# Transformer block with softcap attention, linear attention and routed experts

A Trainium2 kernel in raw Bass, and a series of changes to it. Each change is traced through the code, then its result is given.

`softcap_attention` runs eight head pairs of forty steps, each step one key tile against one query block. The tensor engine issues scores two steps ahead into `scores`, the scalar engine applies the tanh and the exponential, gpsimd masks diagonal tiles, and the tensor engine adds the weighted values in `o_ps`. During pair `p` the one bank `proj_ps` also carries the projections of pair `p + 1` and the output projections of pair `p - 1`. The vector engine splits each projection of pair `p + 1` into a float32r high part and a rest in buffers indexed `1 - a`, and the DMAs of `double_queries` copy query rows into the other half of the partitions. Every engine runs its own stream, and counting semaphores order them.

## The inputs

The reference program's inputs, by name, type and shape:

~~~text
L0_attn_a_x: float32 [1, 2048, 128]
L0_attn_a_w_qkv: float32 [128, 3072]
L0_attn_a_w_gates: float32 [128, 16]
L0_attn_a_w_out: float32 [1024, 128]
L0_attn_b_wq_w: float32 [128, 128]
L0_attn_b_wq_b: float32 [128]
L0_attn_b_wk_w: float32 [128, 128]
L0_attn_b_wk_b: float32 [128]
L0_attn_b_wv_w: float32 [128, 128]
L0_attn_b_wv_b: float32 [128]
L0_attn_b_wo_w: float32 [128, 128]
L0_attn_b_wo_b: float32 [128]
L0_ffn_Wg_s: float32 [256, 128]
L0_ffn_Wu_s: float32 [256, 128]
L0_ffn_Wd_s: float32 [128, 256]
L0_ffn_Wg: float32 [8, 256, 128]
L0_ffn_Wu: float32 [8, 256, 128]
L0_ffn_Wd: float32 [8, 128, 256]
L0_ffn_Wr: float32 [8, 128]
L0_ffn_rb: float32 [8]
~~~

## The kernel

This version passes the check below. Parts that the changes do not touch are left out, as marked.

~~~python
from contextlib import ExitStack
import concourse.bass as bass
from concourse import mybir
F32 = mybir.dt.float32
F32R = mybir.dt.float32r
ACT = mybir.ActivationFunctionType
ALU = mybir.AluOpType
AX = mybir.AxisListType
P = 128
T = 2048
BLK = 512
NB = T // BLK
NT = T // P
EPS = 1e-5
H = 16
DH = 64
PAIRS = H // 2
SOFTCAP = 50.0
KT_PER_BLK = BLK // P
def spread(full, diagonal):
    n, out = len(full) + len(diagonal), []
    ends = [-(-(i + 1) * n // len(diagonal)) - 1 for i in range(len(diagonal))]
    full, diagonal = iter(full), iter(diagonal)
    for i in range(n):
        out.append(next(diagonal) if i in ends else next(full))
    return out
def steps_of_a_pair():
    full = lambda qb: [(qb, j) for j in range(KT_PER_BLK * qb)]
    diagonal = lambda qb: [(qb, KT_PER_BLK * qb + i) for i in range(KT_PER_BLK)]
    steps = []
    for qb in range(1, NB - 1):
        steps += spread(full(qb), diagonal(qb))
    a, b = diagonal(NB - 1), diagonal(0)
    return steps + spread(full(NB - 1), [a[0], b[0], a[1], a[2], b[1], a[3]]) + b[2:]
STEPS = steps_of_a_pair()
NS = len(STEPS)
PLACE = {qb: (qb - 1) % NB for qb in range(NB)}
DIAG = [j >= KT_PER_BLK * qb for qb, j in STEPS]
ND = sum(DIAG)
LAST = [max(n for n in range(NS) if STEPS[n][0] == qb) for qb in range(NB)]
assert sorted(range(NB), key=lambda qb: LAST[qb]) == sorted(range(NB), key=lambda qb: PLACE[qb])
UNITS = 2 * NB
RING = 4
def blk(b, n=BLK):
    return slice(b * n, (b + 1) * n)
class Semaphores:
    def __init__(self, nc, ctx):
        self.nc, self.ctx, self.of = nc, ctx, {}
    def __call__(self, part, name):
        if (part, name) not in self.of:
            self.of[part, name] = self.ctx.enter_context(self.nc.semaphore(f"{part}_{name}"))
        return self.of[part, name]
    def clear(self, *parts):
        with self.nc.Block() as block:
            @block.gpsimd
            def _(pool):
                for (part, _), semaphore in self.of.items():
                    if part in parts:
                        pool.sem_clear(semaphore)
def wait(eng, semaphore, value):
    if not isinstance(value, int) or value > 0:
        eng.wait_ge(semaphore, value)
def layer_norm(nc, sems, x, xn, x_hi, x_lo, name, parts=True):
    Q = P // NB
    with ExitStack() as ctx:
        sb = lambda n, s, d=F32: ctx.enter_context(nc.sbuf_tensor(f"{name}_{n}", s, d))
# ... lines 67 to 74 left out
        mean = ctx.enter_context(nc.psum_tensor(f"{name}_mean", [P, NB, BLK], F32))
        var = ctx.enter_context(nc.psum_tensor(f"{name}_var", [P, BLK], F32))
        spread = ctx.enter_context(nc.psum_tensor(f"{name}_spread", [P, NB - 1, BLK], F32))
# ... lines 78 to 82 left out
        def _(pool):
            nc.gpsimd.memset(mean_of[:], 1.0 / P).then_inc(const_ready, 1)
            nc.gpsimd.memset(eps[:], EPS).then_inc(const_ready, 1)
            nc.gpsimd.memset(pick[:], 0.0).then_inc(zero_ready, 1)
            pool.wait_ge(zero_ready, 1)
            for b in range(NB):
                nc.gpsimd.memset(pick[b * Q:b * Q + 1, b], 1.0).then_inc(const_ready, 1)
        @block.tensor
        def _(pe):
            pe.wait_ge(const_ready, 2)
            for b in range(NB):
                nc.tensor.matmul(mean[:, b], mean_of[:], x[:, blk(b)], start=True, stop=True).then_inc(mean_ready, 1)
            pe.wait_ge(squared_ready, NB)
            for b in range(NB):
                nc.tensor.matmul(var[b * Q:(b + 1) * Q], mean_of[:, 0:Q], squared[:, blk(b)], start=True, stop=True).then_inc(var_ready, 1)
            pe.wait_ge(const_ready, 2 + NB)
            pe.wait_ge(rstd_ready, 1)
            for b in range(NB):
                if b == NB - 1:
                    pe.wait_ge(xn_ready, 1)
                nc.tensor.matmul(spread[:, b % (NB - 1)], pick[:, b], rstd[:], start=True, stop=True).then_inc(spread_ready, 1)
        @block.scalar
        def _(act):
            act.wait_ge(const_ready, 2)
            for b in range(NB):
                act.wait_ge(centred_ready, b + 1)
                nc.scalar.activation(squared[:, blk(b)], centred[:, blk(b)], ACT.Square).then_inc(squared_ready, 1)
            act.wait_ge(var_ready, NB)
            nc.scalar.activation(std[:], var[:], ACT.Sqrt, bias=eps[:, 0:1]).then_inc(std_ready, 1)
            for b in range(NB if parts else 0):
                act.wait_ge(xn_ready, b + 1)
                nc.scalar.copy(x_hi[:, blk(b)], xn[:, blk(b)]).then_inc(hi_ready, 1)
        @block.vector
        def _(dve):
            for b in range(NB):
                dve.wait_ge(mean_ready, b + 1)
                nc.vector.tensor_tensor(centred[:, blk(b)], x[:, blk(b)], mean[:, b], ALU.subtract).then_inc(centred_ready, 1)
            dve.wait_ge(std_ready, 1)
            nc.vector.reciprocal(rstd[:], std[:]).then_inc(rstd_ready, 1)
# ... lines 122 to 130 left out
def values_and_gates(nc, sems, xn, x_hi, x_lo, w_qkv, w_gates, v_dram, gate_dram):
    VD = H * DH
    HALF = VD // 2
    RV = 4
    NPS = 6
    with ExitStack() as ctx:
        sb = lambda n, s, d=F32: ctx.enter_context(nc.sbuf_tensor(f"vg_{n}", s, d))
# ... lines 138 to 144 left out
        v_ps = ctx.enter_context(nc.psum_tensor("vg_v_ps", [P, NPS, BLK], F32))
        g_ps = ctx.enter_context(nc.psum_tensor("vg_g_ps", [H, 2, BLK], F32))
# ... lines 147 to 152 left out
        def _(sp):
            sp.dma_start(wv[:], w_qkv[:, 2 * VD:3 * VD]).then_inc(w_loaded, 16)
            sp.dma_start(wg[:], w_gates).then_inc(wg_loaded, 16)
            for t in range(NT):
# ... lines 157 to 166 left out
        def _(pe):
            pe.wait_ge(split_ready, 1)
            for t in range(NT):
                for half in range(2):
                    n = 2 * t + half
                    if n >= NPS:
                        pe.wait_ge(v_copied_act if half == 0 else v_copied_dve, (n - NPS) // 2 + 1)
                    out, cols = v_ps[:, n % NPS], blk(half, HALF)
                    nc.tensor.matmul(out, x_hi[:, blk(t, P)], wv_hi[:, cols], start=True, stop=False)
# ... lines 176 to 183 left out
        def _(act):
            for t in range(NT):
                act.wait_ge(v_computed, 2 * t + 1)
                if t >= RV:
                    act.wait_ge(v_stored[t % RV], 16 * (t // RV))
                nc.scalar.copy(v_tile[:, t % RV, 0:HALF], v_ps[:, (2 * t) % NPS]).then_inc(v_copied_act, 1)
            for b in range(NB):
                act.wait_ge(g_computed, b + 1)
                nc.scalar.activation(gate[:, blk(b)], g_ps[:, b % 2], ACT.Sigmoid).then_inc(g_ready, 1)
        @block.vector
        def _(dve):
            dve.wait_ge(w_loaded, 16)
            nc.vector.tensor_copy(wv_hi[:], wv[:]).then_inc(hi_ready, 1)
            dve.wait_ge(hi_ready, 1)
            nc.vector.tensor_tensor(wv_lo[:], wv[:], wv_hi[:].bitcast(F32), ALU.subtract).then_inc(split_ready, 1)
            for t in range(NT):
                dve.wait_ge(v_computed, 2 * t + 2)
                if t >= RV:
                    dve.wait_ge(v_stored[t % RV], 16 * (t // RV))
                nc.vector.tensor_copy(v_tile[:, t % RV, HALF:VD], v_ps[:, (2 * t + 1) % NPS]).then_inc(v_copied_dve, 1)
def softcap_attention(nc, sems, x, x_hi, x_lo, w_qkv, w_out, v_dram, gate_dram, den_dram, factor_dram):
    WQK = 2 * P
    PROJ_AT = {4 + 3 * u: u for u in range(UNITS)}
    OUT_LAG, DEN_LAG, DEN_COPY_LAG = 2, 2, 3
    SPLIT_AT, FACTOR_AT = 2, 9
    NORM_AT = {17 + 2 * b: b for b in range(NB)}
    Y_AT = {19 + 2 * b: b for b in range(NB)}
    NW = 2
    with ExitStack() as ctx:
        sb = lambda n, s, d=F32: ctx.enter_context(nc.sbuf_tensor(f"at_{n}", s, d))
        psum = lambda n, s: ctx.enter_context(nc.psum_tensor(f"at_{n}", s, F32))
        sem = lambda n: sems("at", n)
        w_y = sb("w_y", [P, P])
        w_raw = sb("w_raw", [P, WQK])
        w_hi = sb("w_hi", [P, WQK], F32R)
        w_lo = sb("w_lo", [P, WQK], F32R)
        q_hi = [[sb(f"q_hi{a}{h}", [P, T], F32R) for h in range(2)] for a in range(2)]
        q_lo = [[sb(f"q_lo{a}{h}", [P, T], F32R) for h in range(2)] for a in range(2)]
        k_hl = [[sb(f"k_hl{a}{h}", [P, T], F32R) for h in range(2)] for a in range(2)]
        v = [sb(f"v{a}", [P, NT, P]) for a in range(2)]
        capped = sb("capped", [P, 2, 2, BLK])
# ... lines 225 to 234 left out
        factor = sb("factor", [P, 2 * T // P])
        scores = psum("scores", [P, 2, 2, BLK])
        o_ps = psum("o_ps", [P, 2, BLK])
        proj_ps = psum("proj_ps", [P, BLK])
        den_ps = psum("den_ps", [2 * 32, BLK])
        init_ready = sem("init_ready")
        w_loaded, w_hi_ready, w_split = sem("w_loaded"), sem("w_hi_ready"), sem("w_split")
        proj_computed, proj_hi_ready, proj_ready = sem("proj_computed"), sem("proj_hi_ready"), sem("proj_ready")
        v_loaded, q_doubled = sem("v_loaded"), sem("q_doubled")
# ... lines 244 to 251 left out
        def run_pairs(eng, pair):
            pair(0, 0, False)
            pair(1, 1, False)
            with eng.Fori(1, PAIRS // 2 - 1) as i:
                pair(i * 2, 0, False)
                pair(i * 2 + 1, 1, False)
            pair(PAIRS - 2, 0, False)
            pair(PAIRS - 1, 1, True)
        def rows_of(h):
            return slice(h * DH, (h + 1) * DH)
        def is_first(p):
            return isinstance(p, int) and p == 0
        def due(p, a, n, lag):
            for qb in sorted(range(NB), key=lambda qb: PLACE[qb]):
                if LAST[qb] + lag == n and not (isinstance(p, int) and p == PAIRS):
                    yield p, a, qb
                if LAST[qb] + lag - NS == n and not is_first(p):
                    yield p - 1, 1 - a, qb
        def queries(n):
            qb, j = STEPS[n]
            first = max(qb * BLK, j * P)
            return first, (qb + 1) * BLK - first, first - qb * BLK
        @block.sync
        def _(sp):
            def load_weights(p):
                for which in range(2):
                    sp.dma_start(w_raw[:, blk(which, P)], w_qkv[:, bass.ds(p * P + which * H * DH, P)]).then_inc(w_loaded, 16)
            def double_queries(a):
                for q in (q_hi[a], q_lo[a]):
                    for h in range(2):
                        sp.dma_start(q[h][rows_of(1 - h), :].bitcast(F32), q[h][rows_of(h), :].bitcast(F32)).then_inc(q_doubled, 16)
            def load_values(p, a):
                sp.dma_start(v[a][:], v_dram[bass.ds(p, 1)].rearrange("a p t d -> (a p) t d")).then_inc(v_loaded, 16)
            def factors(p, before):
                for stored in den_stored:
                    sp.wait_ge(stored, p * (16 * NB // 2))
                shape = dict(c=2 * T // P)
                sp.dma_start(den_r[:], den_dram[bass.ds(before, 1), 1:3].rearrange("a h (p c) -> (a h p) c", **shape)).then_inc(den_loaded, 16)
                sp.dma_start(gate_r[:], gate_dram[bass.ds(before, 1)].rearrange("a h (p c) -> (a h p) c", **shape)).then_inc(den_loaded, 16)
                wait(sp, y_computed, (p - 1) * NB)
                sp.dma_start(w_y[:], w_out[bass.ds(before * P, P)]).then_inc(w_y_loaded, 16)
                sp.wait_ge(factor_ready, p)
                sp.dma_start(factor_dram.rearrange("h (p c) -> (h p) c", **shape), factor[:]).then_inc(factor_stored, 16)
                sp.wait_ge(factor_stored, p * 16)
                for h in range(2):
                    sp.dma_start(factor_b[h * DH:(h + 1) * DH, :], factor_dram[h:h + 1].broadcast_to([DH, T])).then_inc(factor_loaded, 16)
            def store_denominators(p, qb):
                sp.wait_ge(den_copied, p * NB + PLACE[qb] + 1)
                buffer = PLACE[qb] % 2
                sp.dma_start(den_dram[bass.ds(p, 1), 1:3, blk(qb)].rearrange("a h t -> (a h) t"),
                             den_row[0:33:32, buffer]).then_inc(den_stored[buffer], 16)
            def pair(p, a, last):
                before = p - 1
                if not last:
                    sp.wait_ge(w_split, p + 1)
                    load_weights(p + 1)
                    wait(sp, pv_done, p * NS)
                    sp.wait_ge(v_loaded, p * 16 + 16)
                    load_values(p + 1, 1 - a)
                if not is_first(p):
                    store_denominators(before, 0)
                    factors(p, before)
                if not last:
                    sp.wait_ge(proj_ready, p * UNITS + UNITS + NB)
                    double_queries(1 - a)
                for qb in range(1, NB):
                    store_denominators(p, qb)
            load_weights(0)
            load_values(0, 0)
            sp.wait_ge(proj_ready, NB)
            double_queries(0)
            run_pairs(sp, pair)
            store_denominators(PAIRS - 1, 0)
            factors(PAIRS, PAIRS - 1)
            sp.wait_ge(factor_stored, 16 * PAIRS)
            for stored in den_stored:
                sp.wait_ge(stored, 16 * NB // 2 * PAIRS)
        @block.tensor
        def _(pe):
            def scores_of(g, a, n):
                first, width, _ = queries(n)
                wait(pe, tanh_done, g - 1)
                for h in range(2):
                    keys = k_hl[a][h][:, blk(STEPS[n][1], P)]
                    out = scores[:, n % 2, h, 0:width]
                    nc.tensor.matmul(out, keys, q_hi[a][h][:, first:first + width], start=True, stop=False)
                    last = nc.tensor.matmul(out, keys, q_lo[a][h][:, first:first + width], start=False, stop=True)
                last.then_inc(scores_ready, 1)
            def outputs_of(p, g, a, n):
                qb, j = STEPS[n]
                _, width, at = queries(n)
                if DIAG[n]:
                    pe.wait_ge(masked, p * ND + sum(DIAG[:n]) + 1)
                else:
                    pe.wait_ge(exp_done, g + 1)
                bank = PLACE[qb] % 2
                if j == 0:
                    wait(pe, out_copied, p * NB + PLACE[qb] - 1)
                for h in range(2):
                    last = nc.tensor.matmul(o_ps[h * DH:(h + 1) * DH, bank, at:BLK], v[a][:, j, h * DH:(h + 1) * DH],
                                            probs[:, n % RING, h, 0:width], start=(j == 0), stop=(n == LAST[qb]),
                                            skip_group_check=True)
                last.then_inc(pv_done, 1)
            def project(u, out):
                w, b = u // NB, u % NB
                cols, xs = blk(w, P), blk(b)
                nc.tensor.matmul(out, w_hi[:, cols], x_hi[:, xs], start=True, stop=False)
                nc.tensor.matmul(out, w_hi[:, cols], x_lo[:, xs], start=False, stop=False)
                nc.tensor.matmul(out, w_lo[:, cols], x_hi[:, xs], start=False, stop=True).then_inc(proj_computed, 1)
            def denominators(p, a, qb):
                pe.wait_ge(summed, p * NS + LAST[qb] + 1)
                wait(pe, den_copied, p * NB + PLACE[qb])
                for h in range(2):
                    last = nc.tensor.matmul(den_ps[h * 32:(h + 1) * 32], ones[:], psums[PLACE[qb] % 2][:, h], start=True, stop=True)
                last.then_inc(den_computed, 1)
            def output_projection(p, b, last):
                if not last:
                    pe.wait_ge(proj_ready, (p + 1) * UNITS + sum(at <= n_of_y[b] for at in PROJ_AT))
                wait(pe, y_added, (p - 1) * NB + b)
                if b == 0:
                    pe.wait_ge(w_y_loaded, p * 16)
                pe.wait_ge(normed, (p - 1) * NB + b + 1)
                nc.tensor.matmul(proj_ps[:], w_y[:], factor_b[:, blk(b)], start=True, stop=True).then_inc(y_computed, 1)
            n_of_y = {b: n for n, b in Y_AT.items()}
            def pair(p, a, last):
                for n in range(NS):
                    g = p * NS + n
                    if n + 2 < NS:
                        scores_of(g + 2, a, n + 2)
                    elif not last:
                        if n + 2 == NS:
                            pe.wait_ge(proj_ready, (p + 2) * UNITS)
                            pe.wait_ge(q_doubled, (p + 2) * 64)
                            pe.wait_ge(v_loaded, (p + 2) * 16)
                        scores_of(g + 2, 1 - a, n + 2 - NS)
                    if n in PROJ_AT and not last:
                        if n == min(PROJ_AT):
                            pe.wait_ge(w_split, p + 2)
                        wait(pe, proj_ready, (p + 1) * UNITS + PROJ_AT[n])
                        wait(pe, y_added, (p - 1) * NB + sum(at < n for at in Y_AT))
                        project(PROJ_AT[n], proj_ps[:])
                    if n in Y_AT and not is_first(p):
                        output_projection(p, Y_AT[n], last)
                    for block_done in due(p, a, n, DEN_LAG):
                        denominators(*block_done)
                    if n > 0:
                        outputs_of(p, g - 1, a, n - 1)
                    elif not is_first(p):
                        outputs_of(p - 1, g - 1, 1 - a, NS - 1)
            pe.wait_ge(init_ready, 2)
            pe.wait_ge(w_split, 1)
            for u in range(UNITS):
                wait(pe, proj_ready, u - 3)
                project(u, scores[:, u // 2 % 2, u % 2])
            pe.wait_ge(proj_ready, UNITS)
            pe.wait_ge(q_doubled, 64)
            pe.wait_ge(v_loaded, 16)
            scores_of(0, 0, 0)
            scores_of(1, 0, 1)
            run_pairs(pe, pair)
            outputs_of(PAIRS - 1, PAIRS * NS - 1, 1, NS - 1)
            for n in range(NS):
                for block_done in due(PAIRS, 0, n, DEN_LAG):
                    denominators(*block_done)
            for b in range(NB):
                output_projection(PAIRS, b, True)
        @block.scalar
        def _(act):
            def tanh(g, n):
                width = queries(n)[1]
                act.wait_ge(scores_ready, g + 1)
                wait(act, exp_done, g - 1)
                nc.scalar.activation(capped[:, n % 2, :, 0:width], scores[:, n % 2, :, 0:width], ACT.Tanh,
                                     scale=DH ** -0.5 / SOFTCAP).then_inc(tanh_done, 1)
            def exp(g, n):
                width = queries(n)[1]
                act.wait_ge(tanh_done, g + 1)
                wait(act, pv_done, g + 1 - RING)
                wait(act, summed, g + 1 - RING)
                nc.scalar.activation(probs[:, n % RING, :, 0:width], capped[:, n % 2, :, 0:width], ACT.Exp,
                                     scale=SOFTCAP).then_inc(exp_done, 1)
            def pair(p, a, last):
                for n in range(NS):
                    g = p * NS + n
                    if not (last and n == NS - 1):
                        tanh(g + 1, (n + 1) % NS)
                    exp(g, n)
            for u in range(UNITS):
                act.wait_ge(proj_computed, u + 1)
                w, b = u // NB, u % NB
                for h in range(2):
                    leading = nc.scalar.copy((q_hi, k_hl)[w][0][h][rows_of(h), blk(b)], scores[rows_of(h), u // 2 % 2, u % 2])
                leading.then_inc(proj_hi_ready, 1)
            act.wait_ge(scores_ready, 1)
            width = queries(0)[1]
            nc.scalar.activation(capped[:, 0, :, 0:width], scores[:, 0, :, 0:width], ACT.Tanh,
                                 scale=DH ** -0.5 / SOFTCAP).then_inc(tanh_done, 1)
            run_pairs(act, pair)
        @block.gpsimd
        def _(pool):
            def mask(p, g, n):
                pool.wait_ge(exp_done, g + 1)
                tile = probs[:, n % RING, :, 0:P]
                nc.gpsimd.tensor_tensor(tile, tile, causal[:], ALU.mult).then_inc(masked, 1)
            def normalise(p, a, b):
# ... lines 457 to 460 left out
                nc.gpsimd.tensor_tensor(part, out_t[1 - a][:, blk(b)], part, ALU.mult).then_inc(normed, 1)
            def pair(p, a, last):
                for n in range(NS):
                    if DIAG[n]:
                        mask(p, p * NS + n, n)
                    if n in NORM_AT and not is_first(p):
                        normalise(p, a, NORM_AT[n])
            nc.gpsimd.memset(ones[:], 1.0).then_inc(init_ready, 1)
            nc.gpsimd.memset(causal[:], 1.0).then_inc(init_ready, 1)
# ... lines 470 to 477 left out
        def _(dve):
            def sum_probs(p, g, n):
                qb, j = STEPS[n]
                _, width, at = queries(n)
                if DIAG[n]:
                    dve.wait_ge(masked, p * ND + sum(DIAG[:n]) + 1)
                else:
                    dve.wait_ge(exp_done, g + 1)
                new, total = probs[:, n % RING, :, 0:width], psums[PLACE[qb] % 2][:, :, at:BLK]
                if j == 0:
                    wait(dve, den_computed, p * NB + PLACE[qb] - 1)
                    nc.vector.tensor_copy(total, new).then_inc(summed, 1)
                else:
                    dve.wait_ge(summed, g)
                    nc.vector.tensor_tensor(total, total, new, ALU.add).then_inc(summed, 1)
            def split_weights(p):
                dve.wait_ge(w_loaded, p * (16 * NW) + 16 * NW)
                wait(dve, proj_computed, p * UNITS)
                nc.vector.tensor_copy(w_hi[:], w_raw[:]).then_inc(w_hi_ready, 1)
                dve.wait_ge(w_hi_ready, p + 1)
                nc.vector.tensor_tensor(w_lo[:], w_raw[:], w_hi[:].bitcast(F32), ALU.subtract).then_inc(w_split, 1)
            def split_projection(count, a, u, out, by_act=False):
                w, b = u // NB, u % NB
                hi = [(q_hi, k_hl)[w][a][h][rows_of(h), blk(b)] for h in range(2)]
                lo = [q_lo[a][h][rows_of(h), blk(b)] if w == 0 else k_hl[a][h][rows_of(1 - h), blk(b)] for h in range(2)]
                if not by_act:
                    dve.wait_ge(proj_computed, count + 1)
                    for h in range(2):
                        leading = nc.vector.tensor_copy(hi[h], out[rows_of(h)])
                    leading.then_inc(proj_hi_ready, 1)
                dve.wait_ge(proj_hi_ready, count + 1)
                for h in range(2):
                    rest = nc.vector.tensor_tensor(lo[h], out[rows_of(h)], hi[h].bitcast(F32), ALU.subtract)
                rest.then_inc(proj_ready, 1)
            def copy_outputs(p, a, qb):
                dve.wait_ge(pv_done, p * NS + LAST[qb] + 1)
                if PLACE[qb] == 0:
                    wait(dve, normed, (p - 1) * NB)
                nc.vector.tensor_copy(out_t[a][:, blk(qb)], o_ps[:, PLACE[qb] % 2]).then_inc(out_copied, 1)
            def copy_denominators(p, a, qb):
                place = PLACE[qb]
                dve.wait_ge(den_computed, p * NB + place + 1)
                wait(dve, den_stored[place % 2], (p * (NB // 2) + place // 2) * 16)
                nc.vector.tensor_copy(den_row[:, place % 2], den_ps[:]).then_inc(den_copied, 1)
            def add_outputs(p, b):
                dve.wait_ge(y_computed, (p - 1) * NB + b + 1)
                nc.vector.tensor_tensor(x[:, blk(b)], x[:, blk(b)], proj_ps[:], ALU.add).then_inc(y_added, 1)
            def factors(p):
                dve.wait_ge(den_loaded, p * 32)
                nc.vector.reciprocal(rden[:], den_r[:]).then_inc(rden_ready, 1)
                dve.wait_ge(rden_ready, p)
                wait(dve, factor_stored, (p - 1) * 16)
                nc.vector.tensor_tensor(factor[:], rden[:], gate_r[:], ALU.mult).then_inc(factor_ready, 1)
            def pair(p, a, last):
                for n in range(NS):
                    sum_probs(p, p * NS + n, n)
                    if not last:
                        if n == SPLIT_AT:
                            split_weights(p + 1)
                        if n in PROJ_AT:
                            if n == min(PROJ_AT):
                                wait(dve, scores_ready, p * NS)
                            split_projection((p + 1) * UNITS + PROJ_AT[n], 1 - a, PROJ_AT[n], proj_ps[:])
                    if n == FACTOR_AT and not is_first(p):
                        factors(p)
# ... lines 543 to 559 left out
ROUTED = 8
EXPERTS = 1 + ROUTED
TOP_K = 2
HID = 256
CHUNKS = HID // P
UPB = EXPERTS * CHUNKS
RH = 6
RG = 3
LEAD = 3
def load_experts(nc, sems, wg_t, wu_t, wd_t, wgu_hi, wgu_lo, wd_hi, wd_lo):
    R = 3
    with ExitStack() as ctx:
        sem = lambda n: sems("le", n)
        wgu = ctx.enter_context(nc.sbuf_tensor("le_wgu", [P, R, 2, HID], F32))
        wd = ctx.enter_context(nc.sbuf_tensor("le_wd", [P, R, CHUNKS, P], F32))
# ... lines 575 to 578 left out
        def _(sp):
            for e in range(EXPERTS):
                if e >= R:
                    sp.wait_ge(split, 2 * (e - R + 1))
                r = e % R
                sp.dma_start(wgu[:, r, 0], wg_t[e]).then_inc(loaded[r], 16)
                sp.dma_start(wgu[:, r, 1], wu_t[e]).then_inc(loaded[r], 16)
                sp.dma_start(wd[:, r], wd_t[e].rearrange("(c i) h -> i c h", c=CHUNKS)).then_inc(loaded[r], 16)
        @block.vector
        def _(dve):
            for e in range(EXPERTS):
                r = e % R
                dve.wait_ge(loaded[r], 48 * (e // R + 1))
                nc.vector.tensor_copy(wgu_hi[:, e], wgu[:, r]).then_inc(hi_ready, 1)
                nc.vector.tensor_copy(wd_hi[:, e], wd[:, r]).then_inc(hi_ready, 1)
                dve.wait_ge(hi_ready, 2 * e + 1)
                nc.vector.tensor_tensor(wgu_lo[:, e], wgu[:, r], wgu_hi[:, e].bitcast(F32), ALU.subtract).then_inc(split, 1)
                dve.wait_ge(hi_ready, 2 * e + 2)
                nc.vector.tensor_tensor(wd_lo[:, e], wd[:, r], wd_hi[:, e].bitcast(F32), ALU.subtract).then_inc(split, 1)
def route(nc, sems, xn, wr_t, rb, cw_dram, name):
    with ExitStack() as ctx:
        sb = lambda n, s, d=F32: ctx.enter_context(nc.sbuf_tensor(f"{name}_{n}", s, d))
        sem = lambda n: sems("rt", n)
        E = ROUTED
# ... lines 603 to 614 left out
        logits_ps = ctx.enter_context(nc.psum_tensor(f"{name}_logits_ps", [P, NT, E], F32))
        cw_ps = ctx.enter_context(nc.psum_tensor(f"{name}_cw_ps", [E * NT, P], F32))
# ... lines 617 to 621 left out
        def _(sp):
            sp.dma_start(wr[:], wr_t).then_inc(loaded, 16)
            sp.dma_start(bias[:], rb.unsqueeze(0).broadcast_to([P, E])).then_inc(loaded, 16)
            sp.wait_ge(const_ready, 2)
            sp.dma_start(cw_dram[0].rearrange("(p c) -> p c", p=NT), ones[0:NT, :]).then_inc(stored, 16)
            sp.wait_ge(cw_copied, 1)
            sp.dma_start(cw_dram[1:].rearrange("e (t k) -> (e t) k", k=P), cw_t[:]).then_inc(stored, 16)
            sp.wait_ge(stored, 32)
        @block.gpsimd
        def _(pool):
            nc.gpsimd.memset(before[:], 1.0).then_inc(const_ready, 1)
            nc.gpsimd.memset(ones[:], 1.0).then_inc(const_ready, 1)
            pool.wait_ge(const_ready, 2)
            nc.gpsimd.affine_select(out=before[:], in_=before[:], pattern=[[1, E], [-1, E]], compare_op=ALU.is_gt, fill=0.0,
                                    base=0, channel_multiplier=0).then_inc(before_ready, 1)
            nc.gpsimd.affine_select(out=ident[:], in_=ones[:], pattern=[[1, P]], compare_op=ALU.is_equal, fill=0.0,
                                    base=0, channel_multiplier=-1).then_inc(ident_ready, 1)
        @block.tensor
        def _(pe):
            pe.wait_ge(loaded, 32)
            for t in range(NT):
                mm = nc.tensor.matmul(logits_ps[:, t], xn[:, blk(t, P)], wr[:], start=True, stop=True)
            mm.then_inc(logits_computed, 1)
            pe.wait_ge(ident_ready, 1)
            pe.wait_ge(cw_ready, 1)
            nc.tensor.transpose(cw_ps[:], cw[:].rearrange("p e t -> p (e t)"), ident[:]).then_inc(cw_turned, 1)
        @block.scalar
        def _(act):
            act.wait_ge(logits_ready, 1)
            nc.scalar.activation(probs[:], logits[:], ACT.Sigmoid).then_inc(probs_ready, 1)
# ... lines 652 to 672 left out
def experts(nc, sems, x, x_hi, x_lo, wgu_hi, wgu_lo, wd_hi, wd_lo, cw_dram, name):
    with ExitStack() as ctx:
        sb = lambda n, s, d=F32: ctx.enter_context(nc.sbuf_tensor(f"{name}_{n}", s, d))
# ... lines 676 to 682 left out
        gate_ps = ctx.enter_context(nc.psum_tensor(f"{name}_gate_ps", [P, RG, BLK], F32))
        up_ps = ctx.enter_context(nc.psum_tensor(f"{name}_up_ps", [P, RG, BLK], F32))
        down_ps = ctx.enter_context(nc.psum_tensor(f"{name}_down_ps", [P, 1, BLK], F32))
# ... lines 686 to 695 left out
        def _(sp):
            def load(b, e):
                sp.dma_start(cw[:, e], cw_dram[e:e + 1, bass.ds(b * BLK, BLK)].broadcast_to([P, BLK])).then_inc(cw_loaded[e], 16)
            for e in range(EXPERTS):
                load(0, e)
            with sp.Fori(0, NB - 1) as b:
                for e in range(EXPERTS):
                    sp.wait_ge(scaled, b * EXPERTS + e + 1)
                    load(b + 1, e)
        @block.tensor
        def _(pe):
            def gate_up(b, i):
# ... lines 708 to 710 left out
                for which, out, ready in ((0, gate_ps, gate_ready), (1, up_ps, up_ready)):
# ... lines 712 to 714 left out
                    nc.tensor.matmul(out, hi, xs_lo, start=False, stop=False)
                    nc.tensor.matmul(out, lo, xs_hi, start=False, stop=True).then_inc(ready, 1)
            def down(b, e):
                wait(pe, scaled, b * EXPERTS + e)
# ... lines 719 to 726 left out
                mm.then_inc(down_ready, 1)
            def body(b, first, last):
                for i in range(UPB):
                    if i + LEAD < UPB:
# ... lines 731 to 739 left out
        def _(act):
            def silu_of(b, i):
                wait(act, gate_ready, b * UPB + i + 1)
                wait(act, hid_ready, b * UPB + i - RG + 1)
                nc.scalar.activation(silu[:, i % RG], gate_ps[:, i % RG], ACT.Silu).then_inc(silu_ready, 1)
            def body(b, first, last):
                for i in range(UPB):
                    if i + 1 < UPB:
                        silu_of(b, i + 1)
                    elif not last:
                        silu_of(b + 1, 0)
                    wait(act, hid_ready, b * UPB + i + 1)
                    wait(act, down_ready, b * EXPERTS + (i - RH) // CHUNKS + 1)
                    nc.scalar.copy(hid_hi[:, i % RH], hid[:, i % RG]).then_inc(hi_ready, 1)
            silu_of(0, 0)
            run_blocks(act, body)
        @block.vector
        def _(dve):
# ... lines 758 to 763 left out
            def scale(b, e):
# ... lines 765 to 767 left out
                nc.vector.tensor_tensor(weighted[:, e % RG], cw[:, e], down_ps[:, 0], ALU.mult).then_inc(scaled, 1)
            def body(b, first, last):
                for i in range(UPB):
                    if i + 1 < UPB:
# ... lines 772 to 775 left out
                    wait(dve, down_ready, b * EXPERTS + (i - RH) // CHUNKS + 1)
                    nc.vector.tensor_tensor(hid_lo[:, i % RH], hid[:, i % RG], hid_hi[:, i % RH].bitcast(F32), ALU.subtract).then_inc(lo_ready, 1)
                    if i % CHUNKS == 0 and i:
                        scale(b, i // CHUNKS - 1)
# ... lines 780 to 786 left out
        def _(pool):
            for b in range(NB):
                for e in range(EXPERTS):
                    xs = x[:, blk(b)]
                    pool.wait_ge(scaled, b * EXPERTS + e + 1)
                    wait(pool, added, b * EXPERTS + e)
                    nc.gpsimd.tensor_tensor(xs, xs, weighted[:, e % RG], ALU.add).then_inc(added, 1)
HB = 16
DB = P // HB
PAD = 32
GROUPS = HB * PAD // P
PER_G = HB // GROUPS
STACK = 4
def linear_attention(nc, sems, x, xn, wq_t, wk_t, wv_t, wo_t, bq, bq_groups, bk, bk_groups, bv, bo):
    with ExitStack() as ctx:
        sb_in = lambda c, n, s, d=F32: c.enter_context(nc.sbuf_tensor(f"la_{n}", s, d))
        sb = lambda n, s, d=F32: sb_in(ctx, n, s, d)
        psum = lambda c, n, s: c.enter_context(nc.psum_tensor(f"la_{n}", s, F32))
# ... lines 805 to 820 left out
        NU = len(units)
        lo_steps = [sum({"q_t": 0, "q": 1, "k": 2}[kind] for _, kind, _ in units[:n + 1]) for n in range(NU)]
        BANKS = 6
        with ExitStack() as c:
# ... lines 825 to 833 left out
            def _(pool):
                nc.gpsimd.memset(ones[:], 1.0).then_inc(const_ready, 1)
                pool.wait_ge(const_ready, 1)
                nc.gpsimd.affine_select(out=own_lo[:], in_=ones[:], pattern=[[-DB, HB]], compare_op=ALU.is_ge, fill=0.0,
                                        base=0, channel_multiplier=1).then_inc(own_lo_ready, 1)
                pool.wait_ge(own_lo_ready, 1)
                nc.gpsimd.affine_select(out=own[:], in_=own_lo[:], pattern=[[DB, HB]], compare_op=ALU.is_gt, fill=0.0,
                                        base=DB, channel_multiplier=-1).then_inc(own_ready, 1)
                nc.gpsimd.memset(wo_pad[:], 0.0).then_inc(const_ready, 1)
            @block.sync
            def _(sp):
                for i, src in enumerate((wq_t, wk_t, wv_t)):
                    sp.dma_start(w_nat[:, i], src).then_inc(w_loaded, 16)
                sp.dma_start(bq_c[:], bq.unsqueeze(1)).then_inc(rep_loaded, 16)
                for i, src in enumerate((bq_groups, bk_groups)):
                    for r in range(STACK):
                        sp.dma_start(bias_rep[r * PAD:(r + 1) * PAD, i], src).then_inc(rep_loaded, 16)
                for i, src in enumerate((bk, bv)):
                    sp.dma_start(bkv_r[:, i], src.unsqueeze(0).broadcast_to([P, P])).then_inc(rep_loaded, 16)
                sp.dma_start(bo_c[:], bo.unsqueeze(1)).then_inc(rep_loaded, 16)
                sp.wait_ge(const_ready, 2)
                for j in range(PER_G):
                    sp.dma_start(wo_pad[j * PAD:j * PAD + DB], wo_t.rearrange("(g j d) e -> j d g e", g=GROUPS, j=PER_G)[j]).then_inc(wo_loaded, 16)
                sp.wait_ge(wo_loaded, 16 * PER_G)
            @block.tensor
            def _(pe):
                pe.wait_ge(w_loaded, 16 * 3)
                for n, (b, kind, g) in enumerate(units):
                    if n == 1:
# ... lines 863 to 874 left out
            def _(act):
                act.wait_ge(rep_loaded, 16 * (4 + 2 * STACK))
                for n, (b, kind, g) in enumerate(units):
                    act.wait_ge(qk_computed, n + 1)
                    if kind == "q_t":
                        out, bias = q_t[:, blk(b)], bq_c[:, 0:1]
                    else:
                        out, bias = (q_st if kind == "q" else k_st)[:, g, blk(b)], bias_rep[:, "qk".index(kind), g:g + 1]
                    nc.scalar.activation(out, qk_ps[:, n % BANKS], ACT.Identity, bias=bias).then_inc(qk_hi_ready, 1)
            @block.vector
            def _(dve):
                dve.wait_ge(w_loaded, 16 * 3)
                for i in range(2):
                    nc.vector.tensor_copy(w_rep[:, i], w_nat[:, i].rearrange("p (g d) -> p g d", g=GROUPS).unsqueeze(2)
# ... lines 889 to 892 left out
                for n, (b, kind, g) in enumerate(units):
# ... lines 894 to 897 left out
                    for r in rows:
                        part = (q_st if kind == "q" else k_st)[r, g, blk(b)]
                        nc.vector.scalar_tensor_tensor(out=part, in0=qk_ps[r, n % BANKS], scalar=bias_rep[r, "qk".index(kind), g:g + 1],
                                                       in1=part.bitcast(F32), op0=ALU.add, op1=ALU.subtract).then_inc(lo_ready, 1)
                for t in range(NT):
                    dve.wait_ge(kv_computed, t + 1)
                    nc.vector.tensor_tensor(kv_n[:, t], bkv_r[:], kv_ps[:, t % 2, 0:2 * P].rearrange("p (w d) -> p w d", w=2), ALU.add).then_inc(kv_ready, 1)
        SB = HB * P // BLK
# ... lines 906 to 908 left out
        PER_Y = BLK // P
        with ExitStack() as c:
# ... lines 911 to 920 left out
                def scores_of(t):
                    pe.wait_ge(q_x_ready, t + 1)
                    for g in range(GROUPS):
                        if t > 0:
                            pe.wait_ge(scores_copied, (t - 1) * SB + g + 1)
                        nc.tensor.matmul(scores[:, g * PER_G:(g + 1) * PER_G], k_st[:, g, blk(t, P)], q_x[:, t % 2, g],
                                         start=True, stop=True).then_inc(scores_ready, 1)
# ... lines 928 to 942 left out
                def project(b):
                    pe.wait_ge(out_copied, (b + 1) * PER_Y)
                    if b > 0:
                        pe.wait_ge(y_added, b)
                    for g in range(GROUPS):
                        mm = nc.tensor.matmul(y_ps[:], wo_pad[:, g], out_t[b % 2][:, g], start=(g == 0), stop=(g == GROUPS - 1))
                    mm.then_inc(y_ready, 1)
# ... lines 950 to 963 left out
            def _(act):
                for t in range(NT):
                    for g in range(GROUPS):
                        act.wait_ge(scores_ready, t * SB + g + 1)
                        if t >= 2 and g == 0:
                            act.wait_ge(out_ready, t - 1)
                        heads = slice(g * PER_G, (g + 1) * PER_G)
                        nc.scalar.copy(masked[:, t % 2, heads], scores[:, heads]).then_inc(scores_copied, 1)
            @block.gpsimd
            def _(pool):
                nc.gpsimd.memset(state[:], 0.0).then_inc(state_zeroed, 1)
                for t in range(NT):
                    pool.wait_ge(scores_copied, (t + 1) * SB)
                    m = masked[:, t % 2]
                    nc.gpsimd.affine_select(out=m, in_=m, pattern=[[0, HB], [1, P]], compare_op=ALU.is_ge, fill=0.0, base=0,
                                            channel_multiplier=-1).then_inc(masked_ready, 1)
# ... lines 980 to 1011 left out
def program(nc, x_t, w_qkv, w_gates, w_out, wq_t, bq, wk_t, bk, wv_t, bv, wo_t, bo, bq_groups, bk_groups, wg_t, wu_t, wd_t, wr_t, rb, out_t):
    dram = lambda n, s: nc.dram_tensor(n, s, F32).ap()
# ... lines 1014 to 1018 left out
    with ExitStack() as ctx:
        sb_in = lambda c, n, s, d=F32: c.enter_context(nc.sbuf_tensor(n, s, d))
# ... lines 1021 to 1026 left out
            def _(sp):
                sp.dma_start(x[:], x_t).then_inc(x_loaded, 16)
                sp.wait_ge(x_loaded, 16)
        with ExitStack() as c:
            x_hi, x_lo = parts_in(c, "a")
            with nc.sbuf_tensor("xn_a", [P, T], F32) as xn:
# ... lines 1033 to 1054 left out
            def _(sp):
                sp.dma_start(out_t, x[:]).then_inc(out_stored, 16)
                sp.wait_ge(out_stored, 16)
def kernel(**inputs):
# ... lines 1059 to 1073 left out
    args = [nc.dram_tensor(n, v.shape, mybir.dt.from_np(v.dtype), kind="ExternalInput").ap() for n, v in arrays.items()]
    out = nc.dram_tensor("out_0", (P, T), F32, kind="ExternalOutput").ap()
# ... lines 1076 to 1079 left out
~~~

## The check

Each version is built for the chip and then run in the instruction-level simulator with its race detector on. The run must end, and the outputs must be finite and agree with the reference within bounds. A version can fail by a data race (a PSUM bank conflict among them), a semaphore race, a deadlock, NaN or inf, wrong values, a read of memory that it has not written, or a refusal by the build. The simulator fills memory that was never written with NaN and refuses most reads of bytes that still belong to an earlier tile.

## Change 1, to the kernel above

~~~diff
--- before.py
+++ after.py
@@ -39,7 +39,7 @@
 ND = sum(DIAG)
 LAST = [max(n for n in range(NS) if STEPS[n][0] == qb) for qb in range(NB)]
 assert sorted(range(NB), key=lambda qb: LAST[qb]) == sorted(range(NB), key=lambda qb: PLACE[qb])
-UNITS = 2 * NB
+UNITS = 4 * NB
 RING = 4
 def blk(b, n=BLK):
     return slice(b * n, (b + 1) * n)
@@ -202,13 +202,13 @@
                     dve.wait_ge(v_stored[t % RV], 16 * (t // RV))
                 nc.vector.tensor_copy(v_tile[:, t % RV, HALF:VD], v_ps[:, (2 * t + 1) % NPS]).then_inc(v_copied_dve, 1)
 def softcap_attention(nc, sems, x, x_hi, x_lo, w_qkv, w_out, v_dram, gate_dram, den_dram, factor_dram):
-    WQK = 2 * P
-    PROJ_AT = {4 + 3 * u: u for u in range(UNITS)}
+    WQK = 4 * P
+    PROJ_AT = {4 + 2 * u: u for u in range(UNITS)}
     OUT_LAG, DEN_LAG, DEN_COPY_LAG = 2, 2, 3
     SPLIT_AT, FACTOR_AT = 2, 9
     NORM_AT = {17 + 2 * b: b for b in range(NB)}
     Y_AT = {19 + 2 * b: b for b in range(NB)}
-    NW = 2
+    NW = 4
     with ExitStack() as ctx:
         sb = lambda n, s, d=F32: ctx.enter_context(nc.sbuf_tensor(f"at_{n}", s, d))
         psum = lambda n, s: ctx.enter_context(nc.psum_tensor(f"at_{n}", s, F32))
@@ -275,11 +275,10 @@
         def _(sp):
             def load_weights(p):
                 for which in range(2):
-                    sp.dma_start(w_raw[:, blk(which, P)], w_qkv[:, bass.ds(p * P + which * H * DH, P)]).then_inc(w_loaded, 16)
-            def double_queries(a):
-                for q in (q_hi[a], q_lo[a]):
-                    for h in range(2):
-                        sp.dma_start(q[h][rows_of(1 - h), :].bitcast(F32), q[h][rows_of(h), :].bitcast(F32)).then_inc(q_doubled, 16)
+                    for twice in range(2):
+                        dst = w_raw[:].rearrange("p (w h c d) -> p w h c d", w=2, h=2, c=2)[:, which, :, twice]
+                        src = w_qkv[:, bass.ds(p * P + which * H * DH, P)].rearrange("p (h d) -> p h d", h=2)
+                        sp.dma_start(dst, src).then_inc(w_loaded, 16)
             def load_values(p, a):
                 sp.dma_start(v[a][:], v_dram[bass.ds(p, 1)].rearrange("a p t d -> (a p) t d")).then_inc(v_loaded, 16)
             def factors(p, before):
@@ -311,15 +310,10 @@
                 if not is_first(p):
                     store_denominators(before, 0)
                     factors(p, before)
-                if not last:
-                    sp.wait_ge(proj_ready, p * UNITS + UNITS + NB)
-                    double_queries(1 - a)
                 for qb in range(1, NB):
                     store_denominators(p, qb)
             load_weights(0)
             load_values(0, 0)
-            sp.wait_ge(proj_ready, NB)
-            double_queries(0)
             run_pairs(sp, pair)
             store_denominators(PAIRS - 1, 0)
             factors(PAIRS, PAIRS - 1)
@@ -366,7 +360,7 @@
                 last.then_inc(den_computed, 1)
             def output_projection(p, b, last):
                 if not last:
-                    pe.wait_ge(proj_ready, (p + 1) * UNITS + sum(at <= n_of_y[b] for at in PROJ_AT))
+                    pe.wait_ge(proj_ready, (p + 1) * UNITS + sum(at < n_of_y[b] for at in PROJ_AT))
                 wait(pe, y_added, (p - 1) * NB + b)
                 if b == 0:
                     pe.wait_ge(w_y_loaded, p * 16)
@@ -381,7 +375,6 @@
                     elif not last:
                         if n + 2 == NS:
                             pe.wait_ge(proj_ready, (p + 2) * UNITS)
-                            pe.wait_ge(q_doubled, (p + 2) * 64)
                             pe.wait_ge(v_loaded, (p + 2) * 16)
                         scores_of(g + 2, 1 - a, n + 2 - NS)
                     if n in PROJ_AT and not last:
@@ -404,7 +397,6 @@
                 wait(pe, proj_ready, u - 3)
                 project(u, scores[:, u // 2 % 2, u % 2])
             pe.wait_ge(proj_ready, UNITS)
-            pe.wait_ge(q_doubled, 64)
             pe.wait_ge(v_loaded, 16)
             scores_of(0, 0, 0)
             scores_of(1, 0, 1)
@@ -439,9 +431,7 @@
             for u in range(UNITS):
                 act.wait_ge(proj_computed, u + 1)
                 w, b = u // NB, u % NB
-                for h in range(2):
-                    leading = nc.scalar.copy((q_hi, k_hl)[w][0][h][rows_of(h), blk(b)], scores[rows_of(h), u // 2 % 2, u % 2])
-                leading.then_inc(proj_hi_ready, 1)
+                nc.scalar.copy((q_hi if w < 2 else k_hl)[0][w % 2][:, blk(b)], scores[:, u // 2 % 2, u % 2]).then_inc(proj_hi_ready, 1)
             act.wait_ge(scores_ready, 1)
             width = queries(0)[1]
             nc.scalar.activation(capped[:, 0, :, 0:width], scores[:, 0, :, 0:width], ACT.Tanh,
@@ -498,17 +488,17 @@
                 nc.vector.tensor_tensor(w_lo[:], w_raw[:], w_hi[:].bitcast(F32), ALU.subtract).then_inc(w_split, 1)
             def split_projection(count, a, u, out, by_act=False):
                 w, b = u // NB, u % NB
-                hi = [(q_hi, k_hl)[w][a][h][rows_of(h), blk(b)] for h in range(2)]
-                lo = [q_lo[a][h][rows_of(h), blk(b)] if w == 0 else k_hl[a][h][rows_of(1 - h), blk(b)] for h in range(2)]
+                h = w % 2
+                hi = (q_hi if w < 2 else k_hl)[a][h][:, blk(b)]
                 if not by_act:
                     dve.wait_ge(proj_computed, count + 1)
-                    for h in range(2):
-                        leading = nc.vector.tensor_copy(hi[h], out[rows_of(h)])
-                    leading.then_inc(proj_hi_ready, 1)
+                    nc.vector.tensor_copy(hi, out).then_inc(proj_hi_ready, 1)
                 dve.wait_ge(proj_hi_ready, count + 1)
-                for h in range(2):
-                    rest = nc.vector.tensor_tensor(lo[h], out[rows_of(h)], hi[h].bitcast(F32), ALU.subtract)
-                rest.then_inc(proj_ready, 1)
+                if w < 2:
+                    nc.vector.tensor_tensor(q_lo[a][h][:, blk(b)], out, hi.bitcast(F32), ALU.subtract).then_inc(proj_ready, 1)
+                else:
+                    rest = k_hl[a][h][DH:P, blk(b)]
+                    nc.vector.tensor_tensor(rest, out[DH:P], rest.bitcast(F32), ALU.subtract).then_inc(proj_ready, 1)
             def copy_outputs(p, a, qb):
                 dve.wait_ge(pv_done, p * NS + LAST[qb] + 1)
                 if PLACE[qb] == 0:
~~~

The change projects each head's queries and keys twice through duplicated weight columns, giving sixteen units per pair two steps apart, and removes the `double_queries` DMAs and the `q_doubled` waits. Two things are to be checked: whether every `proj_ps` result is read before `project` or `output_projection` overwrites it, and whether `k_hl` ends with high parts in rows `0:DH` and low parts in `DH:P`.

`PROJ_AT` is 4, 6, up to 34 and `Y_AT` is 19, 21, 23, 25, so no step holds both. `project` waits for `proj_ready` at `(p + 1) * UNITS + PROJ_AT[n]`. The subtract that reads `out` raises it, after `dve.wait_ge(proj_hi_ready, count + 1)` has seen the high copy finish. `output_projection` waits for 8, 9, 10 and 11 units of the pair and for `y_added` at `(p - 1) * NB + b`; `add_outputs` raises that as it reads the bank. `project` at steps 20, 22, 24 and 26 waits for 1, 2, 3 and 4 additions. Each write follows the reads of the result before it.

`load_weights` issues four DMAs, 64 counts, which `16 * NW` expects. Column block `w` holds one head's 64 columns twice, so both halves of `out` are equal. The high copy fills all 128 rows of `k_hl`. After `proj_hi_ready`, the subtract replaces only `k_hl[a][h][DH:P, blk(b)]` with the rest. `q_hi` and `q_lo` carry the query in both halves, so the 128-row product sums both key parts.

Verdict: it passes the check.

Result: the version passed the check.

## Change 2, to the kernel above

~~~diff
--- before.py
+++ after.py
@@ -404,7 +404,6 @@
                 wait(pe, proj_ready, u - 3)
                 project(u, scores[:, u // 2 % 2, u % 2])
             pe.wait_ge(proj_ready, UNITS)
-            pe.wait_ge(q_doubled, 64)
             pe.wait_ge(v_loaded, 16)
             scores_of(0, 0, 0)
             scores_of(1, 0, 1)
~~~

The change removes the tensor engine's wait for `q_doubled` to reach 64 before the first pair's opening `scores_of` calls. Two things are to be checked: whether the DMAs of `double_queries(0)` that read `q_hi[0]` and `q_lo[0]` finish before `split_projection` rewrites those buffers, and whether the rows that those DMAs write are complete before the first pair's `scores_of` reads them.

`double_queries(0)` issues four DMAs, each ending in `.then_inc(q_doubled, 16)`. The next writer of `q_hi[0]` and `q_lo[0]` is `split_projection` in pair 1, from step 4. By then the vector engine has passed `sum_probs` of that pair's step 0, which waits for `exp_done` at 41 and so for the tanh and scores numbered 40. The tensor engine issues those scores after `pe.wait_ge(q_doubled, (p + 2) * 64)` with `p` = 0: 128, all eight DMAs. This place holds.

`scores_of(0, 0, 0)` reads `q_hi[0][0]` on all 128 partitions. The scalar engine writes only rows 0 to 63 of it; rows 64 to 127 come from the DMA. The waits left after the projections are `proj_ready` at 8, raised by the vector engine, and `v_loaded` at 16, raised by `load_values(0, 0)`. The Trainium skill, page "DMA: Bandwidth & Descriptors", says that only a DMA's full completion count shows its data landed. Nothing before this matmul counts `q_doubled`, so it may read rows the DMA has not yet written.

Verdict: it fails with a data race.

Result: the version failed with a data race.

~~~text
RaceCondition: Single-core race (core 0)
READ(at_q_hi00) without proper synchronization with prior op WRITE(at_q_hi00) that updates at_q_doubled to 16, but this READ only waited on at_q_doubled >= 0. The prior op is SDMA packets on HWDGE queue of SP (qSPDynamicHW) engines 0,1,2,3,4,5,6,7,8,9,10,11,12,13,14,15 (#23 on engine 0).
Prior Instruction I-478 :  SP DMACopy wait:S[at_proj_ready]>=4 out=[dt.float32@at_q_hi00_set+131072:[[2048, 64], [1, 2048]]] in=[dt.float32@at_q_hi00_set:[[2048, 64], [1, 2048]]] queue=qSPDynamicHW mode=Copy oob_is_err=True cce_op=AluOpType.bypass single_packet=False ant_dge_precooked=False  update:S[at_q_doubled]+=16
[cut]
~~~

## Change 3, to the kernel above

~~~diff
--- before.py
+++ after.py
@@ -203,11 +203,11 @@
                 nc.vector.tensor_copy(v_tile[:, t % RV, HALF:VD], v_ps[:, (2 * t + 1) % NPS]).then_inc(v_copied_dve, 1)
 def softcap_attention(nc, sems, x, x_hi, x_lo, w_qkv, w_out, v_dram, gate_dram, den_dram, factor_dram):
     WQK = 2 * P
-    PROJ_AT = {4 + 3 * u: u for u in range(UNITS)}
+    PROJ_AT = {5 + 4 * u: u for u in range(UNITS)}
     OUT_LAG, DEN_LAG, DEN_COPY_LAG = 2, 2, 3
-    SPLIT_AT, FACTOR_AT = 2, 9
-    NORM_AT = {17 + 2 * b: b for b in range(NB)}
-    Y_AT = {19 + 2 * b: b for b in range(NB)}
+    SPLIT_AT, FACTOR_AT = 3, 9
+    NORM_AT = {16 + 4 * b: b for b in range(NB)}
+    Y_AT = {18 + 4 * b: b for b in range(NB)}
     NW = 2
     with ExitStack() as ctx:
         sb = lambda n, s, d=F32: ctx.enter_context(nc.sbuf_tensor(f"at_{n}", s, d))
~~~

The change spaces the projection units four steps apart from step 5, moves `SPLIT_AT` to 3, and spaces `NORM_AT` and `Y_AT` four steps apart. Two things are to be checked: whether `project` and `output_projection` still take turns on `proj_ps` in the order that `proj_ready` and `y_added` count, and whether `double_queries` can finish before the next pair's `scores_of` without a cycle of waits.

`PROJ_AT` holds 5, 9, 13, 17, 21, 25, 29, 33 and `Y_AT` holds 18, 22, 26, 30. Four units come first, then the two kinds alternate. `sum(at <= n_of_y[b] for at in PROJ_AT)` gives 4, 5, 6, 7, exactly the units projected by then. `project` at 21, 25, 29, 33 finds `sum(at < n for at in Y_AT)` equal to 1, 2, 3, 4. `proj_ready` and `y_added` are raised by the vector instructions that last read `proj_ps`, so no write meets an unread result.

The query units are 0 to 3, at steps 5 to 17. The sync engine waits for `proj_ready` at `p * UNITS + UNITS + NB`, which the split at step 17 reaches, then issues four DMAs worth 64. Ahead of that, `factors` waits for `factor_ready` from step 9 and for denominators the tensor engine computes at step 1. The `w_y_loaded` DMA that step 18 needs also stands ahead. The tensor engine asks for `q_doubled` at step 38, so these waits point only to earlier steps and close no circle.

Verdict: it passes the check.

Result: the version passed the check.

## Change 4, on top of change 3

~~~diff
--- before.py
+++ after.py
@@ -381,7 +381,6 @@
                     elif not last:
                         if n + 2 == NS:
                             pe.wait_ge(proj_ready, (p + 2) * UNITS)
-                            pe.wait_ge(q_doubled, (p + 2) * 64)
                             pe.wait_ge(v_loaded, (p + 2) * 16)
                         scores_of(g + 2, 1 - a, n + 2 - NS)
                     if n in PROJ_AT and not last:
~~~

The change removes the tensor engine's wait on `q_doubled` that came before the next pair's first `scores_of` near the end of each pair. Two things are to be checked: whether the rows written by `double_queries(1 - a)` are complete before that `scores_of` reads them, and whether those DMAs have finished with `q_hi` and `q_lo` before a later `split_projection` rewrites them.

`double_queries(1 - a)` writes `rows_of(1 - h)` of `q_hi[1 - a]` and `q_lo[1 - a]` with four DMAs. In pair 0 they start once `proj_ready` reaches 12 and raise `q_doubled` from 64 to 128. At step 38 the tensor engine waits for `proj_ready` at 16 and `v_loaded` at 32, and `scores_of(40, 1, 0)` adds `tanh_done` at 39. The vector engine, `load_values(1, 1)` and the scalar engine raise these; the four DMAs raise none. `load_values` shares their queue, but the Trainium skill, page "DMA: Bandwidth & Descriptors", says the same queue does not order completion. The one wait on `q_doubled` still ahead of this read is the opening 64, met by `double_queries(0)`. The matmul reads all 128 rows of `q_hi[1][0]`, unordered against the DMA writing rows 64 to 127.

`split_projection` rewrites `q_hi[1]` in pair 2 from step 5, after `scores_ready` at 80. No wait on `q_doubled` counts those DMAs there either. That count of 80 includes the scores numbered 40, so the read in pair 0 is met first.

Verdict: it fails with a data race.

Result: the version failed with a data race.

~~~text
RaceCondition: Single-core race (core 0)
READ(at_q_hi10) without proper synchronization with prior op WRITE(at_q_hi10) that updates at_q_doubled to 80, but this READ only waited on at_q_doubled >= 64. The prior op is SDMA packets on HWDGE queue of SP (qSPDynamicHW) engines 0,1,2,3,4,5,6,7,8,9,10,11,12,13,14,15 (#30 on engine 0).
Prior Instruction I-488 :  SP DMACopy wait:S[at_proj_ready]>=12 out=[dt.float32@at_q_hi10_set+131072:[[2048, 64], [1, 2048]]] in=[dt.float32@at_q_hi10_set:[[2048, 64], [1, 2048]]] queue=qSPDynamicHW mode=Copy oob_is_err=True cce_op=AluOpType.bypass single_packet=False ant_dge_precooked=False  update:S[at_q_doubled]+=16
[cut]
~~~

## Change 5, on top of change 3

~~~diff
--- before.py
+++ after.py
@@ -203,9 +203,9 @@
                 nc.vector.tensor_copy(v_tile[:, t % RV, HALF:VD], v_ps[:, (2 * t + 1) % NPS]).then_inc(v_copied_dve, 1)
 def softcap_attention(nc, sems, x, x_hi, x_lo, w_qkv, w_out, v_dram, gate_dram, den_dram, factor_dram):
     WQK = 2 * P
-    PROJ_AT = {5 + 4 * u: u for u in range(UNITS)}
+    PROJ_AT = {4 + 4 * u: u for u in range(UNITS)}
     OUT_LAG, DEN_LAG, DEN_COPY_LAG = 2, 2, 3
-    SPLIT_AT, FACTOR_AT = 3, 9
+    SPLIT_AT, FACTOR_AT = 2, 9
     NORM_AT = {16 + 4 * b: b for b in range(NB)}
     Y_AT = {18 + 4 * b: b for b in range(NB)}
     NW = 2
~~~

The change starts the projection units at step 4 instead of 5, still four steps apart, and moves `SPLIT_AT` from 3 to 2. Two things are to be checked: whether each `proj_ps` result is consumed before the next `project` or `output_projection` writes it, and whether `split_weights` and the first `split_projection` rewrite `w_hi`, `w_lo` and `q_hi` only after their last readers.

`PROJ_AT` is 4, 8, 12, 16, 20, 24, 28, 32 and `Y_AT` is 18, 22, 26, 30. `output_projection` waits for 4, 5, 6 and 7 units of the pair, the number projected before each. `project` at 20, 24, 28 and 32 waits for 1, 2, 3 and 4 additions, and each unit waits for all units before it. `proj_ready` and `y_added` rise with the last vector read of `proj_ps`, so each result is consumed first.

`split_weights(p + 1)` at step 2 waits for `proj_computed` at `(p + 1) * 8`, every unit through the one at step 32 of pair `p - 1`, or for `p` = 0 the opening eight. The count rides on a unit's third matmul, and the Trainium skill, page "TensorE: Matmul & The Clock Gate", says matmuls complete in program order; `w_hi` and `w_lo` have no reader left. At step 4, `wait(dve, scores_ready, p * NS)` covers all scores of pair `p - 1`, the last matmuls on buffers `1 - a`. Before the first of those, the tensor engine awaited `q_doubled` at `p * 64`, which counts the DMAs on these buffers. Pair 0 fills buffer 1 for the first time.

Verdict: it passes the check.

Result: the version passed the check.
